# A change to a kernel

A Trainium2 kernel in raw Bass. Each change is traced through the code before it is run; then its result is given, and at the end why.

## The inputs

From the reference program:

~~~python
kernel_name = 'mk_adaln_d4_jaxref_r8_b19b7d'
~~~

The reference program's inputs, by name, type and shape:

~~~text
L0_attn_x: float32 [2, 1024, 128]
L0_attn_Wq: float32 [128, 128]
L0_attn_Wk: float32 [128, 128]
L0_attn_Wv: float32 [128, 128]
L0_attn_Wo: float32 [128, 128]
L0_attn_delta: float32 [128]
L0_attn_G1: float32 [128, 64]
L0_attn_G2: float32 [64, 128]
L0_attn_norm_w: float32 [128]
L0_ffn_w1_w: float32 [512, 128]
L0_ffn_w1_s: float32 [512]
L0_ffn_w2_w: float32 [512, 128]
L0_ffn_w2_s: float32 [512]
L0_ffn_h1_w: float32 [512, 512]
L0_ffn_h1_s: float32 [512]
L0_ffn_h2_w: float32 [512, 512]
L0_ffn_h2_s: float32 [512]
L0_ffn_w3_w: float32 [128, 512]
L0_ffn_w3_s: float32 [128]
L0_c: float32 [2, 128]
L0_wmod: float32 [128, 768]
L1_attn_Wq: float32 [128, 128]
L1_attn_Wk: float32 [128, 128]
L1_attn_Wv: float32 [128, 256]
L1_attn_Wg: float32 [128, 256]
L1_attn_gk_w1: float32 [128, 16]
L1_attn_gk_w2: float32 [16, 128]
L1_attn_gk_b2: float32 [128]
L1_attn_g_norm_w: float32 [64]
L1_attn_Wo: float32 [256, 128]
L1_ffn_W1: float32 [128, 512]
L1_ffn_b1: float32 [512]
L1_ffn_A1: float32 [3, 128, 8]
L1_ffn_B1: float32 [3, 8, 512]
L1_ffn_R1: float32 [128, 3]
L1_ffn_W2: float32 [512, 128]
L1_ffn_b2: float32 [128]
L1_ffn_A2: float32 [3, 512, 8]
L1_ffn_B2: float32 [3, 8, 128]
L1_ffn_R2: float32 [512, 3]
L1_c: float32 [2, 128]
L1_wmod: float32 [128, 768]
L2_attn_W_in: float32 [512, 128]
L2_attn_conv_w: float32 [256, 1, 4]
L2_attn_conv_b: float32 [256]
L2_attn_A_log: float32 [256, 16]
L2_attn_D: float32 [256]
L2_attn_W_out: float32 [128, 256]
L2_ffn_w1_w: float32 [512, 128]
L2_ffn_w1_s: float32 [512]
L2_ffn_w2_w: float32 [512, 128]
L2_ffn_w2_s: float32 [512]
L2_ffn_h1_w: float32 [512, 512]
L2_ffn_h1_s: float32 [512]
L2_ffn_h2_w: float32 [512, 512]
L2_ffn_h2_s: float32 [512]
L2_ffn_w3_w: float32 [128, 512]
L2_ffn_w3_s: float32 [128]
L2_c: float32 [2, 128]
L2_wmod: float32 [128, 768]
L3_attn_W_query: float32 [16, 128, 8]
L3_attn_W_key: float32 [16, 128, 8]
L3_attn_W_val: float32 [16, 128, 8]
L3_attn_W_out: float32 [16, 8, 128]
L3_ffn_Wqkv: float32 [6, 128, 3072]
L3_ffn_q_scale: float32 [6, 64]
L3_ffn_k_scale: float32 [6, 64]
L3_ffn_Wo: float32 [6, 1024, 128]
L3_ffn_ln_g: float32 [6, 128]
L3_ffn_ln_b: float32 [6, 128]
L3_ffn_W1: float32 [6, 128, 682]
L3_ffn_b1: float32 [6, 682]
L3_ffn_W2: float32 [6, 341, 128]
L3_ffn_b2: float32 [6, 128]
L3_c: float32 [2, 128]
L3_wmod: float32 [128, 768]
~~~

## The kernel

This version passes the check below. Parts that the changes do not touch are left out, as marked.

~~~python
from contextlib import ExitStack
import numpy as np
import concourse.bass as bass
from concourse import mybir
F32 = mybir.dt.float32
BF16 = mybir.dt.bfloat16
ALU = mybir.AluOpType
ACT = mybir.ActivationFunctionType
AX = mybir.AxisListType.X
P = 128
BATCH = 2
SEQ = 1024
TOK = BATCH * SEQ
TILES = TOK // P
BT = SEQ // P
BLK = 512
NBLK = TOK // BLK
# ... lines 18 to 27 left out
PACKS = {
    "const": [("ident", P), ("picks", P), ("band", 64), ("band0", 64), ("cT", 2 * LAYERS)],
    "mod": [("wmod", LAYERS * 6 * P)],
    "l0": [("wq", P), ("wk", P), ("wv", P), ("g1", 64), ("g2", P), ("wo", P), ("delta", 1), ("nw", 1)],
    "tern": [("w1", HID), ("w2", HID), ("h1", HB * HID), ("h2", HB * HID), ("w3", HB * P),
             ("s1", HB), ("s2", HB), ("sh1", HB), ("sh2", HB), ("s3", P)],
    "l1": [("wq", P), ("wk", P), ("wv", 256), ("wg", 256), ("gk1", 16), ("gk2", P), ("b2", 1), ("nw", 1),
           ("wo", 2 * P)],
    "mole": [("w1", HID), ("ar1", 27), ("b1", HID), ("w2", HB * (P + 27)), ("b2", P)],
    "l2": [("win", 512), ("cw", 8), ("cb", 2), ("alog", 32), ("d", 2), ("wout", 2 * P)],
    "l3": [("wq", P), ("wk", P), ("wv", P), ("wo", P)],
    "deep": [("wqkv", 3072), ("wo", 8 * P), ("w1", 682), ("w2", 3 * P), ("b1", 6), ("b2", 1),
# ... lines 40 to 44 left out
    at = 0
# ... lines 46 to 53 left out
    def __init__(self, arena, at=0):
        self.arena, self.at = arena, at
# ... lines 56 to 74 left out
def mod_tensor(nc, pe, m, s):
# ... lines 76 to 84 left out
    for l in range(LAYERS):
        for g, part in enumerate(GATES):
            for b in range(BATCH):
# ... lines 88 to 108 left out
    at = (l * 4 + 2 * sub + which) * 2 + b
    return m.modc[:, at:at + 1]
def gate_row(m, l, sub, b):
    at = (sub * 2 + b) * P
# ... lines 113 to 134 left out
def ln_tensor(nc, pe, m, s, k):
    for g in range(NBLK):
        pe.wait_ge(s["xn"], TILES * k + 4 * (g + 1))
        for t in range(4):
            last = nc.tensor.transpose(m.ps[:, g, t * P:(t + 1) * P], m.xn[:, 4 * g + t, :], m.ident)
        last.then_inc(s["turned"], 1)
def ln_scalar(nc, act, m, s, k, l, sub):
    for g in range(NBLK):
        b = g // (NBLK // BATCH)
# ... lines 144 to 148 left out
def add_gated(nc, dve, m, ps, t0, n, row, tmp):
    nc.vector.tensor_tensor(tmp, ps, row, ALU.mult)
    dve.drain()
    return nc.vector.tensor_tensor(m.x[:, t0:t0 + n, :], m.x[:, t0:t0 + n, :], tmp, ALU.add)
# ... lines 153 to 167 left out
    at = (FINE + 1) * BLOCK
# ... lines 169 to 171 left out
def gla_tensor(nc, pe, m, s, g):
    T = nc.tensor
# ... lines 174 to 220 left out
    for n in range(TILES):
# ... lines 222 to 229 left out
        if c < BT - 1:
            u = b * (BT - 1) + c
            pe.wait_ge(s["state"], u)
            T.transpose(m.ps[:, 7, 0:P], g.ks[:, quarter % 2, cols], m.ident).then_inc(s["kturned"], 1)
# ... lines 234 to 255 left out
    def turned(i):
        pe.wait_ge(s["o_norm"], 4 * (i + 1))
        for k in range(blocks):
            n = i * blocks + k
            if n >= 4:
                pe.wait_ge(s["oT"], n - 3)
            for t in range(4):
                last = T.transpose(m.ps[:, n % 4, t * P:(t + 1) * P], g.o[:, 4 * i + t, k * P:(k + 1) * P], m.ident)
            last.then_inc(s["o_turned"], 1)
    def projected(i):
        pe.wait_ge(s["oT"], blocks * (i + 1))
        for t in range(4):
            for k in range(blocks):
                last = T.matmul(m.ps[:, 4 + i, t * P:(t + 1) * P], g.oT[:, k, (4 * i + t) * P:(4 * i + t + 1) * P],
                                g.wo[:, k, :], start=k == 0, stop=k == blocks - 1)
        last.then_inc(s["y"], 1)
    turned(0)
    pe.wait_ge(s["o_read"], TILES)
    for i in range(1, NBLK):
        turned(i)
        projected(i - 1)
    projected(NBLK - 1)
# ... lines 278 to 281 left out
def gla_scalar(nc, act, m, s, g):
    A = nc.scalar.activation
# ... lines 284 to 286 left out
    def taken(kind):
        for n, (job, i) in enumerate(jobs):
# ... lines 289 to 293 left out
            if kind == "q":
                done = (A(g.qT[:, cols], bank, ACT.Silu) if g.layer == 0 else
                        A(g.qT[:, cols], bank, ACT.Copy, scale=g.qscale))
            elif kind == "k":
                done = (A(g.z[:, cols], bank, ACT.Identity, bias=g.zbias) if g.layer == 0 else
                        A(g.kT[:, cols], bank, ACT.Copy))
            elif kind == "low":
                done = A(g.lowT[:, cols], m.ps[0:g.low, n % 8, :], ACT.Copy)
            elif kind == "z":
                done = A(g.z[:, cols], bank, ACT.Identity, bias=g.zbias)
            elif kind == "v":
                done = A(g.v[:, i * per:(i + 1) * per, :], bank.rearrange("p (a b) -> p a b", a=per), ACT.Copy)
# ... lines 306 to 327 left out
    def picks(n, pair):
# ... lines 329 to 331 left out
        for lev in (FINE, FINE + 1):
            for key, query, size, at in level_blocks(lev):
                A(g.at[key:key + size, n % 2, heads, query:query + size], m.ps[key:key + size, bank:bank + 2, at:at + size],
                  ACT.Copy)
        act.wait_ge(s["masked"], 2 * job + 2)
        for k in range(0, P, BLOCK):
            last = A(g.at[k:k + BLOCK, n % 2, heads, k:k + BLOCK], g.block[k:k + BLOCK, job % 2, :, :], ACT.Copy)
# ... lines 339 to 376 left out
    for n in range(TILES):
# ... lines 378 to 382 left out
        if c < BT - 1:
            u = b * (BT - 1) + c
            act.wait_ge(s["kturned"], u + 1)
            A(g.ksT[:, :], m.ps[:, 7, 0:P], ACT.Copy).then_inc(s["kcopied"], 1)
# ... lines 387 to 401 left out
    for n in range(blocks * NBLK):
        i, k = divmod(n, blocks)
        act.wait_ge(s["o_turned"], n + 1)
        A(g.oT[:, k, i * BLK:(i + 1) * BLK], m.ps[:, n % 4, :], ACT.Identity,
          scale=g.nw).then_inc(s["oT"], 1)
def gla_vector(nc, dve, m, s, g):
    V = nc.vector
# ... lines 409 to 459 left out
    def normed(n):
        dve.wait_ge(s["rms"], n + 1)
        o3 = g.o[:, n, :].rearrange("p (a b) -> p a b", b=g.dv)
        V.tensor_tensor(o3, o3, spread(g.ms[:, n * g.heads:(n + 1) * g.heads], g.dv), ALU.mult).then_inc(s["o_norm"], 1)
# ... lines 464 to 470 left out
    for n in range(TILES):
# ... lines 472 to 503 left out
        if n >= 2:
            normed(n - 2)
# ... lines 506 to 516 left out
    normed(TILES - 2)
    normed(TILES - 1)
    for i in range(NBLK):
        dve.wait_ge(s["y"], i + 1)
        b = i // (NBLK // BATCH)
        add_gated(nc, dve, m, m.ps[:, 4 + i, :].rearrange("p (a b) -> p a b", a=4), 4 * i, 4,
# ... lines 523 to 530 left out
GLA_SEMS = ("proj", "proj_read", "soft", "diff", "exped", "level", "scored", "masked", "picked", "kturned",
            "kcopied", "update", "state", "o_made", "squared", "o_read", "ms", "rms", "o_norm", "o_turned", "oT", "y")
def gla_setup(m, layer):
# ... lines 534 to 548 left out
    g.wo = v("wo").rearrange("p (a b) -> p a b", b=P)
# ... lines 550 to 555 left out
    two = lambda: a.take(2 * SPAN4).rearrange("p (a b) -> p a b", a=2)
    g.es, g.qs, g.ks = two(), two(), two()
    at_at = a.at
    g.at = a.take(2 * g.heads * P).rearrange("p (a h b) -> p a h b", a=2, h=g.heads)
# ... lines 560 to 579 left out
    g.oT = late.take(g.vd // P * TOK).rearrange("p (a b) -> p a b", b=TOK)
    return g
def tern_tensor(nc, pe, m, s, f):
    T = nc.tensor
# ... lines 584 to 636 left out
def tern_vector(nc, dve, m, s, f):
# ... lines 638 to 644 left out
    for b in range(BATCH):
        nc.vector.tensor_tensor(f.row[:, b, :], f.s3, gate_row(m, f.layer, FFN, b), ALU.mult)
    dve.drain()
    for i in range(NBLK):
        dve.wait_ge(s["y"], f.done["y"] + i + 1)
        add_gated(nc, dve, m, m.ps[:, i, :].rearrange("p (a b) -> p a b", a=4), 4 * i, 4,
# ... lines 651 to 678 left out
def mole_tensor(nc, pe, m, s, f):
    T = nc.tensor
    pe.wait_ge(m.loaded["mole"], 16)
    for t in range(TILES):
        last = T.matmul(m.ps[:, 0, t * 32:t * 32 + 27], m.hT[:, t * P:(t + 1) * P], f.ar1, start=True, stop=True)
    last.then_inc(s["low"], 1)
    pe.wait_ge(s["gated"], 1)
    for i in range(NBLK):
        for t in range(4):
            last = T.transpose(m.ps[:, 1 + i, t * P:(t + 1) * P], f.zg[:, 4 * i + t, :], m.ident)
# ... lines 689 to 711 left out
    for i in range(NBLK):
        if i >= 2:
            pe.wait_ge(s["zT"], NBLK + i - 1)
        for t in range(4):
            last = T.transpose(m.ps[:, 6 + i % 2, t * P:(t + 1) * P], f.zg[:, 4 * i + t, :], m.ident)
# ... lines 717 to 725 left out
def mole_scalar(nc, act, m, s, f):
    for layer in range(2):
        act.wait_ge(s["logits"], layer + 1)
        nc.scalar.activation(f.lg[:, :, :], f.lg[:, :, :], ACT.Exp).then_inc(s["exped"], 1)
        for i in range(NBLK):
# ... lines 731 to 734 left out
            nc.scalar.activation(f.zT[:, i * BLK:(i + 1) * BLK], m.ps[:, bank, :], ACT.Copy).then_inc(s["zT"], 1)
# ... lines 736 to 741 left out
def mole_vector(nc, dve, m, s, f):
    V = nc.vector
# ... lines 744 to 777 left out
    for bank in range(6):
# ... lines 779 to 782 left out
        add_gated(nc, dve, m, wide[:, :, 0:P], tiles[0], n, repeat(gate_row(m, 1, FFN, bank // 3), n),
# ... lines 784 to 801 left out
def ssm_tensor(nc, pe, m, s, f):
    T = nc.tensor
# ... lines 804 to 813 left out
    def projected(j, t):
        return T.matmul(m.ps[:, t // 4, (t % 4) * P:(t % 4 + 1) * P], f.y[:, j, t * P:(t + 1) * P], f.wout[:, j, :],
                        start=j == 0 and t % 4 == 0, stop=j == INB - 1, skip_group_check=True)
    for j in range(INB):
        for st in range(STATES):
            k = j * STATES + st
            for i in range(NBLK):
                pe.wait_ge(s["scanned"], 2 * k + i // 2 + 1)
                last = T.matmul(m.ps[:, 4 * j + i, :], m.ident, f.h[:, k % 2, i * BLK:(i + 1) * BLK], start=st == 0,
                                stop=st == STATES - 1)
            last.then_inc(s["summed"], 1)
            if j == 1 and st >= 2:
                if st == 2:
                    pe.wait_ge(s["mixed"], NBLK)
                for t in range((st - 2) * TILES // (STATES - 2), (st - 1) * TILES // (STATES - 2)):
                    projected(0, t)
    for i in range(NBLK):
        pe.wait_ge(s["mixed"], NBLK + i + 1)
        for t in range(4 * i, 4 * i + 4):
            last = projected(1, t)
        last.then_inc(s["out"], 1)
def ssm_scalar(nc, act, m, s, f):
    A = nc.scalar.activation
    n = 0
    for j in SSM_ORDER:
        for i in range(NBLK):
            act.wait_ge(s["proj"], n + 1)
            if j < INB:
                b, half = divmod(i, 2)
                at = TAPS - 1 + half * BLK
                done = A(f.xs[:, j, b, at:at + BLK], m.ps[:, n % 8, :], ACT.Copy)
# ... lines 845 to 879 left out
def ssm_vector(nc, dve, m, s, f):
    V = nc.vector
    V.memset(f.xs[:, :, :, 0:TAPS - 1], 0.0)
    dve.drain()
    for j in range(INB):
        dve.wait_ge(s["proj_read"], (j + 1) * NBLK)
        acc = f.acc[:, j, :].rearrange("p (b t) -> p b t", b=BATCH)
        V.tensor_scalar(acc, f.xs[:, j, :, 0:SEQ], f.cw[:, j, 0:1], None, ALU.mult)
        for tap in range(1, TAPS):
            dve.drain()
            last = V.scalar_tensor_tensor(acc, f.xs[:, j, :, tap:tap + SEQ], f.cw[:, j, tap:tap + 1], acc, ALU.mult,
                                          ALU.add)
        last.then_inc(s["conv"], 1)
    def delta(j):
        dve.wait_ge(s["soft"], 2 * j + 2)
        if j == 0:
            V.tensor_scalar(f.arate[:, :], f.arate[:, :], -1.0, None, ALU.mult)
        V.scalar_tensor_tensor(f.dt[:, j, :], f.xc[:, j, :], 0.0, f.dt[:, j, :], ALU.max, ALU.add).then_inc(s["delta"], 1)
    def mix(j):
        dve.wait_ge(s["summed"], (j + 1) * STATES)
        for i in range(NBLK):
            cols = slice(i * BLK, (i + 1) * BLK)
            y = f.y[:, j, cols]
            V.tensor_tensor(y, m.ps[:, 4 * j + i, :], f.res[:, j, cols], ALU.mult)
            dve.drain()
            V.scalar_tensor_tensor(y, y, f.d[:, j:j + 1], f.xc[:, j, cols], ALU.add, ALU.mult).then_inc(s["mixed"], 1)
    dve.wait_ge(s["soft"], 1)
    V.tensor_tensor(f.bx[:, 0, :], f.xc[:, 0, :], f.xc[:, 0, :], ALU.mult)
    delta(0)
    for k in range(INB * STATES):
        j = k // STATES
        if k == 12:
            delta(1)
        if k == STATES + 1:
            mix(0)
        dve.wait_ge(s["decayed"], k + 1)
        if k >= 2:
            dve.wait_ge(s["summed"], k - 1)
        for b in range(BATCH):
            half = slice(b * SEQ, (b + 1) * SEQ)
            V.tensor_tensor_scan(f.h[:, k % 2, half], f.decay[:, k % 2, half], f.bx[:, j, half], 0.0, ALU.mult,
                                 ALU.add).then_inc(s["scanned"], 1)
    mix(1)
    for i in range(NBLK):
        dve.wait_ge(s["out"], i + 1)
        add_gated(nc, dve, m, m.ps[:, i, :].rearrange("p (a b) -> p a b", a=4), 4 * i, 4,
                  repeat(gate_row(m, 2, ATTN, i // 2), 4), f.tmp[:, i % 2, :].rearrange("p (a b) -> p a b", a=4))
SSM_SEMS = ("proj", "proj_read", "conv", "soft", "delta", "decayed", "scanned", "summed", "mixed", "out")
def ssm_setup(m):
    f = Memory()
    v = lambda name: view(m.packs["l2"], "l2", name)
    f.win, f.cb, f.d, f.alog = v("win"), v("cb"), v("d"), v("alog")
    f.cw = v("cw").rearrange("p (a b) -> p a b", a=INB)
    f.wout = v("wout").rearrange("p (a b) -> p a b", a=INB)
    a = Carver(m.arena)
    two = lambda n: a.take(2 * n).rearrange("p (a b) -> p a b", a=2)
    f.xs = a.take(INB * BATCH * (SEQ + TAPS - 1)).rearrange("p (a b t) -> p a b t", a=INB, b=BATCH)
    f.res, f.xc, f.dt, f.bx, f.decay, f.h = (two(TOK) for _ in range(6))
    f.acc, f.y = f.bx, f.dt
    f.arate = a.take(INB * STATES)
    f.tmp = f.decay[:, 0, 0:2 * BLK].rearrange("p (a b) -> p a b", a=2)
    return f
HEADS, KD = 16, 8
PAIRS = BATCH * HEADS
STACK = 9 * KD
MAX_AT = 96
RING = 4
ROUNDS = PAIRS // RING
S_JOBS = 2 * BT + 1
LEAD = 2
def pair_at(r, par, ahead=0):
    return r + (par + ahead) // RING, (par + ahead) % RING
def pair_steps(eng, step):
    for par in range(RING):
        step(0, par, par == 0, False)
    with eng.Fori(1, ROUNDS - 1) as r:
        for par in range(RING):
            step(r, par, False, False)
    for par in range(RING):
        step(ROUNDS - 1, par, False, par >= RING - LEAD)
# ... lines 960 to 965 stand in the diff
    for n, (kind, b, half) in enumerate(HEAD_JOBS):
        i = 2 * b + half
        if n >= 8:
            pe.wait_ge(s["subtracted"], (n - 8) // 2 + 1)
        if kind < 2:
            last = T.matmul(m.ps[:, n % 8, :], (f.wq, f.wk)[kind], m.hT[:, i * BLK:(i + 1) * BLK], start=True, stop=True)
        else:
            for t in range(4):
                last = T.matmul(m.ps[:, n % 8, t * P:(t + 1) * P], m.hT[:, (4 * i + t) * P:(4 * i + t + 1) * P], f.wv,
                                start=True, stop=True)
        last.then_inc(s["proj"], 1)
    pe.wait_ge(s["subtracted"], 8)
    pe.wait_ge(s["v_read"], 4)
    def scores_job(r, par, j):
        n = RING * r + par
        job = n * S_JOBS + j
        bank = (par + j) % 2
        if j == 0:
            pe.wait_ge(s["stack"][par], 16 * 6 * (r + 1))
        if not isinstance(job, int) or job >= 2:
            pe.wait_ge(s["s_read"], job - 1)
        if j < 2 * BT:
            T.matmul(m.ps[:, bank, :], f.qst[par][0:MAX_AT, (j // 2) * P:(j // 2 + 1) * P],
                     f.kst[par][0:MAX_AT, (j % 2) * BLK:(j % 2 + 1) * BLK], start=True, stop=True)\
                .then_inc(s["s_made"], 1)
        else:
            pe.wait_ge(s["maxima"], n + 1)
            T.transpose(m.ps[0:BT, bank, 0:P], f.mcol[:, :], m.ident).then_inc(s["s_made"], 1)
    def exponents(r, par, kt):
        n = RING * r + par
        if kt == 0:
            pe.wait_ge(s["mrow"][par % 2], 16 * (2 * r + par // 2 + 1))
        job = n * BT + kt
        if not isinstance(job, int) or job >= 2:
            pe.wait_ge(s["exped"], job - 1)
        for half in range(2):
            last = T.matmul(m.ps[:, 2 + 2 * (kt % 2) + half, :], f.kst[par][:, kt * P:(kt + 1) * P],
                            f.qst[par][:, half * BLK:(half + 1) * BLK], start=True, stop=True)
        last.then_inc(s["st_made"], 1)
    def values(r, par, kt):
        n = RING * r + par
        pe.wait_ge(s["exped"], n * BT + kt + 1)
        if kt == 0:
            pe.wait_ge(s["vcopied"], n + 1)
            if not isinstance(n, int) or n >= 2:
                pe.wait_ge(s["o_read"], n - 1)
        for g in range(4):
            last = T.matmul(m.ps[32 * g:32 * g + 32, 6 + par % 2, 0:QUARTER], f.vst[par][:, kt, :],
                            f.prob[:, kt, g * QUARTER:(g + 1) * QUARTER], start=kt == 0, stop=kt == BT - 1,
                            skip_group_check=True)
        if kt == BT - 1:
            last.then_inc(s["pv"], 1)
    def turn(r, par):
        n = RING * r + par
        pe.wait_ge(s["osum"], n + 1)
        for j in range(2):
            last = T.transpose(m.ps[:, 6 + par % 2, QUARTER + j * P:QUARTER + (j + 1) * P], f.osum[par % 2][:, j * P:(j + 1) * P], m.ident)
        last.then_inc(s["o_turned"], 1)
    def step(r, par, first, last):
        ahead = pair_at(r, par, LEAD)
        before = pair_at(r, par, -1)
        for kt in range(BT):
            exponents(r, par, kt)
            if kt >= 2:
                values(r, par, kt - 2)
            elif not first:
                values(*before, kt + BT - 2)
            if kt == 0 and not first and not (last and par == RING - 1):
                scores_job(*pair_at(r, par, LEAD - 1), 2 * BT)
            if not last:
                scores_job(*ahead, 2 * kt)
# ... lines 1037 to 1042 stand in the diff
    pair_steps(pe, step)
# ... lines 1044 to 1061 stand in the diff
        return m.ps[:, n % 8:n % 8 + 2, :]
    for b in range(BATCH):
        at = 6 * b
        for a in range(2):
            act.wait_ge(s["proj"], at + 2 * a + 2)
            A(f.parts[a][b][:, 0, :].rearrange("p (a b) -> p a b", a=2), two_banks(at + 2 * a), ACT.Copy)\
                .then_inc(s["rounded"], 1)
        for a in range(2):
            act.wait_ge(s["subtracted"], 4 * b + a + 1)
            A(f.parts[a][b][:, 1, :], f.rest[a], ACT.Copy).then_inc(s["rounded"], 1)
        for half in range(2):
            act.wait_ge(s["proj"], at + 5 + half)
            A(f.v[:, b, :, 4 * half:4 * half + 4, :].rearrange("p h t v -> p t h v"),
              m.ps[:, (at + 4 + half) % 8, :].rearrange("p (t h v) -> p t h v", t=4, h=HEADS), ACT.Copy)\
                .then_inc(s["v_read"], 1)
    def collect(r, par):
        n = RING * r + par
        act.wait_ge(s["pv"], n + 1)
        if not isinstance(n, int) or n >= 2:
            act.wait_ge(s["o_turned"], n - 1)
        A(f.osum[par % 2], m.ps[:, 6 + par % 2, 0:QUARTER], ACT.Copy).then_inc(s["osum"], 1)
    def place(r, par):
        n = RING * r + par
        act.wait_ge(s["o_turned"], n + 1)
        A(f.all[:, bass.ds(n * (BT * WIDTH), BT * WIDTH)].rearrange("p (g j v) -> p g j v", j=2, v=WIDTH),
          m.ps[:, 6 + par % 2, QUARTER:2 * QUARTER].rearrange("p (j g v) -> p g j v", j=2, g=4)[:, :, :, 0:WIDTH], ACT.Copy)\
            .then_inc(s["o_read"], 1)
    def step(r, par, first, last):
        n = RING * r + par
        for kt in range(BT):
            act.wait_ge(s["st_made"], n * BT + kt + 1)
            slot = 2 + 2 * (kt % 2)
            A(f.prob[:, kt, :].rearrange("p (a b) -> p a b", a=2), m.ps[:, slot:slot + 2, :], ACT.Exp,
              scale=float(KD) ** -0.5).then_inc(s["exped"], 1)
            if kt == 3 and not first:
                collect(*pair_at(r, par, -1))
            if kt == 6 and not first:
                place(*pair_at(r, par, -1))
# ... lines 1100 to 1114 stand in the diff
            at = (6 * b + 2 * a) % 8
            dve.wait_ge(s["rounded"], 4 * b + a + 1)
            if b > 0:
                dve.drain()
            V.tensor_tensor(f.rest[a].rearrange("p (a b) -> p a b", a=2), m.ps[:, at:at + 2, :],
                            f.parts[a][b][:, 0, :].rearrange("p (a b) -> p a b", a=2), ALU.subtract).then_inc(s["subtracted"], 1)
        for a in range(2):
            dve.wait_ge(s["rounded"], 4 * b + a + 3)
            V.tensor_tensor(f.parts[a][b][:, 2, :], f.rest[a], f.parts[a][b][:, 1, :], ALU.subtract).then_inc(s["subtracted"], 1)
    def row_max(r, par, j):
        n = RING * r + par
        dve.wait_ge(s["s_made"], n * S_JOBS + j + 1)
        V.tensor_reduce(f.mp[:, j:j + 1], m.ps[:, (par + j) % 2, :], AX, ALU.max).then_inc(s["s_read"], 1)
    def maxima(r, par):
        n = RING * r + par
        dve.drain()
        mp = f.mp[:, :].rearrange("p (a b) -> p a b", b=2)
        V.tensor_tensor(f.mcol[:, :], mp[:, :, 0], mp[:, :, 1], ALU.max).then_inc(s["maxima"], 1)
        dve.wait_ge(s["s_made"], n * S_JOBS + S_JOBS)
        if not isinstance(n, int) or n >= 1:
            dve.wait_ge(s["mparts"], n)
        V.tensor_scalar(f.mneg[:, :], m.ps[0:BT, par % 2, 0:P], -1.0, None, ALU.mult).then_inc(s["s_read"], 1)
        dve.drain().then_inc(s["mneg"], 1)
    def step(r, par, first, last):
        if not last:
            ahead = pair_at(r, par, LEAD)
            for j in range(2 * BT):
                row_max(*ahead, j)
            maxima(*ahead)
    for n in range(LEAD):
        for j in range(2 * BT):
# ... lines 1146 to 1152 stand in the diff
        V.reciprocal(f.recip[b].rearrange("p (t h) -> p t h", t=BT), got[:, :, :, KD])
        dve.drain()
        for t in range(BT):
# ... lines 1156 to 1165 stand in the diff
        nc.gpsimd.memset(f.vst[par][:, :, :], 0.0)
# ... lines 1167 to 1172 stand in the diff
        n = RING * r + par
        if not isinstance(r, int) or r >= 1:
            pool.wait_ge(s["pv"], n - RING + 1)
        nc.gpsimd.tensor_copy(f.vst[par][:, :, 0:KD],
                              f.vflat[:, bass.ds(n * (BT * KD), BT * KD)].rearrange("p (a b) -> p a b", b=KD))\
            .then_inc(s["vcopied"], 1)
    def split(r, par):
        G = nc.gpsimd
        n = RING * r + par
        pool.wait_ge(s["mneg"], n + 1)
        if not isinstance(n, int) or n >= 1:
            pool.wait_ge(s["mstored"], 16 * n)
        G.tensor_tensor(f.mparts[:, 0, :], f.mneg[:, :], f.zeros, ALU.add)
        pool.drain()
        G.tensor_tensor(f.mneg[:, :], f.mneg[:, :], f.mparts[:, 0, :], ALU.subtract)
        pool.drain()
        G.tensor_copy(f.mparts[:, 1, :], f.mneg[:, :])
        pool.drain()
        G.tensor_tensor(f.mparts[:, 2, :], f.mneg[:, :], f.mparts[:, 1, :], ALU.subtract).then_inc(s["mparts"], 1)
    def step(r, par, first, last):
        if not isinstance(r, int) or 1 <= RING * r + par <= PAIRS - RING:
            pair(*pair_at(r, par, RING - 1))
        if not last:
            split(*pair_at(r, par, LEAD))
    for par in range(RING):
        pair(0, par)
    for n in range(LEAD):
        split(0, n)
    pair_steps(pool, step)
def mha_sync(nc, sp, m, s, f):
    def regroup(b):
        rows = slice(b * HEADS, (b + 1) * HEADS)
        for part, (made, before) in enumerate((("rounded", 0), ("rounded", 2), ("subtracted", 2))):
            for a, dst in enumerate((f.scr_q, f.scr_k)):
                sp.wait_ge(s[made], 4 * b + before + a + 1)
                for at in ((part, part + 3) if a == 0 and part < 2 else (part,)):
                    sp.dma_start(dst[rows, at, :, :].rearrange("n k t -> n k t"), f.parts[a][b][:, part, :])\
                        .then_inc(s["grouped"], 16)
    def stacks(r, par):
        n = RING * r + par
        if not isinstance(r, int) or r >= 1:
            sp.wait_ge(s["pv"], n - RING + 1)
        q_rows = f.scr_q.rearrange("n p k t -> (n p k) t")
        k_rows = f.scr_k.rearrange("n p k t -> (n p k) t")
        for a in range(3):
            at = slice(a * 3 * KD, (a + 1) * 3 * KD)
            sp.dma_start(f.qst[par][at, :], q_rows[bass.ds(n * (5 * KD) + a * KD, 3 * KD), :])\
                .then_inc(s["stack"][par], 16)
            sp.dma_start(f.kst[par][at, :], k_rows[bass.ds(n * (3 * KD), 3 * KD), :]).then_inc(s["stack"][par], 16)
    def maxima(r, par):
        n = RING * r + par
        sp.wait_ge(s["mparts"], n + 1)
        sp.dma_start(f.scr_m[par].rearrange("s (q t) -> q s t", q=BT), f.mparts[:, :, :]).then_inc(s["mstored"], 16)
        sp.wait_ge(s["mstored"], 16 * n + 16)
        sp.dma_start(f.qst[par][MAX_AT:MAX_AT + 3, :], f.scr_m[par]).then_inc(s["mrow"][par % 2], 16)
    def step(r, par, first, last):
        ahead = pair_at(r, par, LEAD + 1)
        if not isinstance(r, int) or RING * r + par + LEAD + 1 < PAIRS:
            stacks(*ahead)
        if not last:
            maxima(*pair_at(r, par, LEAD))
# ... lines 1234 to 1239 stand in the diff
        maxima(0, n)
    sp.wait_ge(s["grouped"], 2 * 8 * 16)
    pair_steps(sp, step)
MHA_SEMS = ("proj", "rounded", "subtracted", "v_read", "grouped", "stack0", "stack1", "stack2", "stack3", "s_made",
            "s_read", "maxima", "mneg", "mparts", "mstored", "mrow0", "mrow1", "st_made", "exped", "vcopied", "pv", "osum",
            "o_turned", "o_read", "normed", "flat", "oT", "y")
def mha_setup(m):
    f = Memory()
    nc = m.d["nc"]
    v = lambda name: view(m.packs["l3"], "l3", name)
    f.wq, f.wk, f.wv, f.wo = v("wq"), v("wk"), v("wv"), v("wo")
    f.scr_q = nc.dram_tensor("scr_q", (PAIRS, 5, KD, SEQ), BF16).ap()
    f.scr_k = nc.dram_tensor("scr_k", (PAIRS, 3, KD, SEQ), BF16).ap()
    f.scr_m = nc.dram_tensor("scr_m", (RING, 3, SEQ), BF16).ap()
    a = Carver(m.arena, DEEP_AT // 2)
    f.qst = [a.bf16(SEQ) for _ in range(RING)]
    f.kst = [a.bf16(SEQ) for _ in range(RING)]
    f.vst = [a.take(BT * 32).rearrange("p (a b) -> p a b", b=32) for _ in range(RING)]
    f.vflat = a.take(TOK)
    f.v = f.vflat.rearrange("p (b h t v) -> p b h t v", b=BATCH, h=HEADS, t=BT)
    f.osum = [a.take(QUARTER) for _ in range(2)]
    f.mp, f.mcol = a.take(2 * BT), a.take(BT)
    f.mneg, f.zeros = a.take(P)[0:BT, :], a.take(P)[0:BT, :]
    f.mparts = a.bf16(3 * P + 128)[0:BT, 0:3 * P].rearrange("p (s t) -> p s t", s=3)
    f.all = a.take(PAIRS * BT * WIDTH)
    f.prob = a.take(BT * SEQ).rearrange("p (a b) -> p a b", a=BT)
    early = Carver(m.arena, a.at)
    f.parts = [[early.bf16(3 * SEQ).rearrange("p (s t) -> p s t", s=3) for _ in range(BATCH)] for _ in range(2)]
    f.rest = [early.take(SEQ) for _ in range(2)]
    late = Carver(m.arena, a.at)
    f.recip = [late.take(P) for _ in range(BATCH)]
    f.o = [late.take(SEQ).rearrange("p (t f) -> p t f", t=BT) for _ in range(BATCH)]
    f.oT = [late.take(SEQ) for _ in range(BATCH)]
    f.tmp = late.take(2 * BLK).rearrange("p (a b) -> p a b", a=2)
    return f
DH = 64
LH = 16
INNER = LH * DH
QB = INNER // P
WIN = 32
WINS = P // WIN
HALF = P // 2
SPAN = 2 * WIN
KEYS = WIN + P
FRONT = WIN + 1
GROUP = 4
NORM_SHIFT = 2.0 ** 20
GUARD = 1e-24
FF = 341
FF_ROWS = [P, P, FF - 2 * P]
HALVES = DEPTH * BATCH
VISITS = HALVES * BT
BLOCKS = VISITS // 4
Q_AT, K_AT = 2, 0
V_AT = 2
PROB_AT = 0
HEADS_AT = 6
START_V = 4
def deep_at(t):
    h, c = divmod(t, BT)
    rnd, b = divmod(h, BATCH)
    return h, c, rnd, b
def v_moves(t):
    return sum(4 + (u % BT != 0) for u in range(t % 2, t + 1, 2))
def deep_tensor(nc, pe, m, s, f):
    T = nc.tensor
    pe.wait_ge(s["ready"], 1)
    def project(t, at, j, rows):
        w = f.w[deep_at(t)[2] % 2]
        for half in range(2):
            last = T.matmul(m.ps[0:rows.stop - rows.start, at + half, :], f.xs[t % 2][:, rows],
                            w.wqkv[:, j * INNER + half * BLK:j * INNER + (half + 1) * BLK], start=True, stop=True)
        return last
    def queries(t):
        if t % (BATCH * BT) == 0:
            rnd = deep_at(t)[2]
            pe.wait_ge(s["weights"][rnd % 2], 16 * (rnd // 2 + 1))
        project(t, Q_AT, 0, slice(WIN, KEYS)).then_inc(s["qk_made"], 1)
    def keys(t):
        project(t, K_AT, 1, slice(WIN, KEYS)).then_inc(s["qk_made"], 1)
    def values(t, at):
        project(t, at, 2, slice(WIN, KEYS)).then_inc(s["v_made"], 1)
    def turn(src, k0, bank):
        for i in range(4):
            last = T.transpose(m.ps[:, bank, i * P:(i + 1) * P], src[:, (k0 + i) * P:(k0 + i + 1) * P], m.ident)
# ... lines 1325 to 1343 left out
    def probs(j):
        for i in range(GROUP):
            last = T.transpose(m.ps[:, PROB_AT + j, i * P:(i + 1) * P], f.flat_prob[:, 4 * j + i, :], m.ident)
# ... lines 1347 to 1358 left out
    def outputs(t):
        w = f.w[deep_at(t)[2] % 2]
        for k in range(QB):
            last = T.matmul(m.ps[:, 6, 0:P], w.wo[:, k, :], f.oT[:, k, :], start=k == 0, stop=k == QB - 1)
# ... lines 1363 to 1369 left out
        at = gate * FF + k * P
# ... lines 1371 to 1399 left out
    def ffn_taken(t):
# ... lines 1401 to 1411 left out
        elif r == 3 and q >= 1:
            if q >= 2:
                pe.wait_ge(s["added"], q - 1)
# ... lines 1415 to 1437 left out
    def visit(t):
# ... lines 1439 to 1444 left out
        if behind:
            pe.wait_ge(s["normed"], 2 * t)
# ... lines 1447 to 1484 left out
        pe.wait_ge(s["normed"], 2 * t + 1)
# ... lines 1486 to 1489 left out
    def end(t):
        pe.wait_ge(s["exped"], 4 * t + 4)
        pe.wait_ge(s["p_copied"], 2 * t + 1)
        pe.wait_ge(s["normed"], 2 * t + 2)
# ... lines 1494 to 1500 left out
    def final(i, bank):
        for t in range(4 * i, 4 * i + 4):
            b, c = divmod(t, BT)
            last = T.transpose(m.ps[:, bank, (t % 4) * P:(t % 4 + 1) * P],
                               f.xa[:, b, FRONT + c * P:FRONT + (c + 1) * P], m.ident)
# ... lines 1506 to 1510 left out
    pe.wait_ge(s["added"], n - 1)
# ... lines 1512 to 1531 left out
    pe.wait_ge(s["added"], n)
# ... lines 1533 to 1541 left out
    pe.wait_ge(s["added"], n + 1)
    final(3, 1)
def deep_scalar(nc, act, m, s, f):
    A = nc.scalar.activation
    act.wait_ge(s["ready"], 1)
    def wide(at, rows=P):
# ... lines 1548 to 1556 left out
    def stage(t):
        h, c, rnd, b = deep_at(t)
        if h >= BATCH and c % 4 == 0:
            act.wait_ge(s["added"], t // 4 - 2 * BATCH + 1)
        to = f.xs[t % 2]
        A(to[0:64, :], f.xa[0:64, b, 1 + c * P:1 + c * P + KEYS], ACT.Copy)
        A(to[64:P, :], f.xa[64:P, b, c * P:c * P + KEYS], ACT.Copy)
# ... lines 1564 to 1567 left out
        A(ss, ss, ACT.Ln, scale=NORM_SHIFT)
        act.drain()
        A(ss, ss, ACT.Exp, scale=-0.5).then_inc(s["rnorm"], 1)
    def turned(t):
        kT = f.kT[t % 2]
        before = repeat(f.xa[:, 0, 0:WIN], QB) if t % BT == 0 else f.kT[1 - t % 2][:, :, P:KEYS]
        A(kT[:, :, 0:WIN], before, ACT.Copy)
        act.wait_ge(s["qk_turned"], 2 * t + 1)
        A(kT[:, :, WIN:KEYS], m.ps[:, 4:6, :].rearrange("p a (i b) -> p (a i) b", b=P), ACT.Copy)
        act.wait_ge(s["qk_turned"], 2 * t + 2)
        A(f.qT, m.ps[:, 6:8, :].rearrange("p a (i b) -> p (a i) b", b=P), ACT.Copy).then_inc(s["turned"], 1)
# ... lines 1579 to 1585 left out
        A(f.dev, f.dev, ACT.Exp, scale=-0.5).then_inc(s["rstd"], 1)
# ... lines 1587 to 1597 left out
    def start():
        act.wait_ge(s["weights"][0], 16)
        A(f.spare, f.eps, ACT.Copy)
# ... lines 1601 to 1609 left out
    def visit(t):
# ... lines 1611 to 1646 left out
        for e in range(2):
            for u in range(2):
                to, got = f.turned_probs(0, e, u)
                last = A(to, got, ACT.Copy)
# ... lines 1651 to 1662 left out
def deep_vector(nc, dve, m, s, f):
    V = nc.vector
    for x in (f.xa, f.xb):
        V.memset(x[:, :, 0:FRONT], 0.0)
    V.tensor_copy(f.xa[:, :, FRONT:FRONT + SEQ], m.hT[:, :].rearrange("p (b t) -> p b t", b=BATCH))
# ... lines 1668 to 1673 left out
    V.tensor_scalar(f.centre, m.ident, -1.0 / P, None, ALU.add)
# ... lines 1675 to 1694 left out
    def rotate_queries(t):
        if t % (BATCH * BT) == 0:
# ... lines 1697 to 1723 left out
    def copy_heads(t):
        dve.wait_ge(s["heads"], t + 1)
        V.tensor_copy(f.oT, m.ps[:, 6:8, :].rearrange("p a (i b) -> p (a i) b", b=P)).then_inc(s["o_copied"], 1)
# ... lines 1727 to 1745 left out
    def add_second(n, bank):
        w, b = f.w[n // 4 % 2], n // 2 % BATCH
        here = slice(FRONT + n % 2 * BLK, FRONT + (n % 2 + 1) * BLK)
        dve.wait_ge(s["filled"], f.fills["second", n, 0])
        V.scalar_tensor_tensor(f.xa[:, b, here], m.ps[:, bank, :], w.b2, f.xb[:, b, here], ALU.add, ALU.add)\
            .then_inc(s["added"], 1)
# ... lines 1752 to 1817 left out
    def final(i, bank):
        dve.wait_ge(s["final"], i + 1)
        add_gated(nc, dve, m, m.ps[:, bank, :].rearrange("p (a b) -> p a b", a=4), 4 * i, 4,
# ... lines 1821 to 1844 left out
def deep_gpsimd(nc, pool, m, s, f):
    G = nc.gpsimd
    pool.wait_ge(s["ready"], 1)
    def normalise(t, j):
        pool.wait_ge(s["recip"], 2 * t + j + 1)
        here = f.prob[:, 8 * j:8 * j + 8, :]
        G.tensor_tensor(here, here, spread(f.rsum[t % 2][:, 8 * j:8 * j + 8], SPAN), ALU.mult).then_inc(s["normed"], 1)
# ... lines 1852 to 1867 left out
    def shift(n):
        b, at = n // 2 % BATCH, FRONT + n % 2 * BLK
# ... lines 1870 to 1915 left out
def deep_sync(nc, sp, m, s, f):
# ... lines 1917 to 1935 left out
    for t in range(VISITS):
# ... lines 1937 to 1940 left out
        if b == 0 and c == BT - 1 and 0 < rnd and rnd + 1 < DEPTH:
            sp.wait_ge(s["added"], 4 * rnd)
# ... lines 1943 to 1945 left out
DEEP_SEMS = ("rotary", "weights0", "weights1", "ready", "staged", "tables", "qk_made", "products", "q_squared", "k_squared",
             "sumsq", "rnorm", "rotated", "qk_turned", "turned", "scored", "maxima", "exped", "p_made", "p_copied", "v_made",
             "v_copied", "v_spread0", "v_spread1", "heads", "normed", "recip", "o_copied", "y", "added_y", "shifted", "filled", "c_read", "rstd", "hn",
             "g_copied", "gelu", "glu", "added", "final")
def deep_setup(m):
# ... lines 1951 to 1956 left out
    for buf in f.wbuf:
# ... lines 1958 to 1960 left out
        w.wo = view(buf, "deep", "wo").rearrange("p (a b) -> p a b", a=QB)
# ... lines 1962 to 1964 left out
    f.xa, f.xb = (old.take(BATCH * (FRONT + SEQ)).rearrange("p (b t) -> p b t", b=BATCH) for _ in range(2))
    f.oT = old.take(INNER).rearrange("p (a b) -> p a b", b=P)
# ... lines 1967 to 2002 left out
def build(nc, d, out):
    with ExitStack() as ctx:
# ... lines 2005 to 2010 left out
        m.ps = ctx.enter_context(nc.psum_tensor("ps", [P, 8, BLK], F32))
# ... lines 2012 to 2023 left out
        m.ident = view(m.packs["const"], "const", "ident")
# ... lines 2025 to 2161 left out
    seen = (i >= WIN) | ((j <= i + WIN) & (j >= i))
# ... lines 2163 to 2167 left out
def kernel(**inputs):
# ... lines 2169 to 2172 left out
    arrays = {
        "const": pack("const", {"ident": np.eye(P, dtype=np.float32), "picks": picks, "band": band, "band0": band0,
# ... lines 2175 to 2179 left out
        "l0": pack("l0", {"wq": i["L0_attn_Wq"], "wk": i["L0_attn_Wk"], "wv": i["L0_attn_Wv"],
                          "g1": i["L0_attn_G1"], "g2": i["L0_attn_G2"], "wo": i["L0_attn_Wo"],
                          "delta": col(i["L0_attn_delta"]), "nw": col(i["L0_attn_norm_w"])}),
        "l1": pack("l1", {"wq": i["L1_attn_Wq"], "wk": i["L1_attn_Wk"], "wv": i["L1_attn_Wv"],
                          "wg": i["L1_attn_Wg"], "gk1": i["L1_attn_gk_w1"], "gk2": i["L1_attn_gk_w2"],
                          "b2": col(i["L1_attn_gk_b2"]),
                          "nw": col(np.concatenate([i["L1_attn_g_norm_w"]] * 2)), "wo": by_rows(i["L1_attn_Wo"])}),
# ... lines 2187 to 2197 left out
        "l3": pack("l3", {"wq": i["L3_attn_W_query"].transpose(1, 0, 2).reshape(P, P),
                          "wk": i["L3_attn_W_key"].transpose(1, 0, 2).reshape(P, P),
                          "wv": i["L3_attn_W_val"].transpose(1, 0, 2).reshape(P, P),
                          "wo": i["L3_attn_W_out"].reshape(P, P)}),
# ... lines 2202 to 2211 left out
    arrays["deep"] = np.stack([pack("deep", {
        "wqkv": g("Wqkv")[r], "wo": by_rows(g("Wo")[r]), "w1": g("W1")[r], "w2": by_rows(g("W2")[r]),
# ... lines 2214 to 2220 left out
    out = nc.dram_tensor("out", (BATCH, SEQ, P), F32, kind="ExternalOutput").ap()
# ... lines 2222 to 2224 left out
~~~

## The check

Each version is built for the chip and then run in the instruction-level simulator with its race detector on. The run must end, and the outputs must be finite and agree with the reference within bounds. A version can fail by a data race, a semaphore race, a deadlock, NaN or inf, wrong values, a read of memory that it has not written, or a refusal by the build. The simulator fills memory that was never written with NaN and refuses most reads of bytes that still belong to an earlier tile.

## Change 1, to the kernel above

~~~diff
--- before.py
+++ after.py
@@ -960,6 +960,7 @@
 HEAD_JOBS = [(kind, b, half) for b in range(BATCH) for kind in range(3) for half in range(2)]
 QUARTER = SEQ // 4
 WIDTH = KD + 1
+MHA_OUT = (0, 1, 6, 7)
 def mha_tensor(nc, pe, m, s, f):
     T = nc.tensor
     pe.wait_ge(m.loaded["l3"], 16)
@@ -1037,6 +1038,24 @@
                 scores_job(*ahead, 2 * kt + 1)
             if kt == 5 and not first:
                 turn(*before)
+            if last and par == RING - 1:
+                if kt == 1:
+                    flat(0)
+                if kt == 4:
+                    projected(0)
+    def flat(b):
+        pe.wait_ge(s["normed"], b + 1)
+        pe.wait_ge(s["s_read"], PAIRS * S_JOBS)
+        for t in range(BT):
+            out = T.transpose(m.ps[:, 2 * b + t // 4, (t % 4) * P:(t % 4 + 1) * P], f.o[b][:, t, :], m.ident)
+        out.then_inc(s["flat"], 1)
+    def projected(b):
+        pe.wait_ge(s["oT"], b + 1)
+        for t in range(BT):
+            out = T.matmul(m.ps[:, MHA_OUT[2 * b + t // 4], (t % 4) * P:(t % 4 + 1) * P], f.oT[b][:, t * P:(t + 1) * P],
+                           f.wo, start=True, stop=True)
+            if t % 4 == 3:
+                out.then_inc(s["y"], 1)
     for n in range(LEAD):
         for j in range(S_JOBS):
             scores_job(0, n, j)
@@ -1044,18 +1063,8 @@
     for kt in range(BT - 2, BT):
         values(ROUNDS - 1, RING - 1, kt)
     turn(ROUNDS - 1, RING - 1)
-    for b in range(BATCH):
-        pe.wait_ge(s["normed"], b + 1)
-        for t in range(BT):
-            last = T.transpose(m.ps[:, 2 * b + t // 4, (t % 4) * P:(t % 4 + 1) * P], f.o[b][:, t, :], m.ident)
-        last.then_inc(s["flat"], 1)
-    for b in range(BATCH):
-        pe.wait_ge(s["oT"], b + 1)
-        for t in range(BT):
-            last = T.matmul(m.ps[:, 4 + 2 * b + t // 4, (t % 4) * P:(t % 4 + 1) * P], f.oT[b][:, t * P:(t + 1) * P], f.wo,
-                            start=True, stop=True)
-            if t % 4 == 3:
-                last.then_inc(s["y"], 1)
+    flat(1)
+    projected(1)
 def mha_scalar(nc, act, m, s, f):
     A = nc.scalar.activation
     def two_banks(n):
@@ -1100,15 +1109,13 @@
     pair_steps(act, step)
     collect(ROUNDS - 1, RING - 1)
     place(ROUNDS - 1, RING - 1)
-    for b in range(BATCH):
-        act.wait_ge(s["flat"], b + 1)
-        A(f.oT[b].rearrange("p (a b) -> p a b", a=2), m.ps[:, 2 * b:2 * b + 2, :], ACT.Copy).then_inc(s["oT"], 1)
+    act.wait_ge(s["flat"], BATCH)
+    A(f.oT[1].rearrange("p (a b) -> p a b", a=2), m.ps[:, 2:4, :], ACT.Copy).then_inc(s["oT"], 1)
 def mha_vector(nc, dve, m, s, f):
     V = nc.vector
-    for par in range(RING):
-        V.memset(f.kst[par][64:96, :], 0.0)
-        V.memset(f.qst[par][64:P, :], 0.0)
-        V.memset(f.kst[par][96:P, :], 1.0)
+    V.memset(f.kst[0][64:96, :], 0.0)
+    V.memset(f.qst[0][64:P, :], 0.0)
+    V.memset(f.kst[0][96:P, :], 1.0)
     dve.drain()
     for b in range(BATCH):
         for a in range(2):
@@ -1146,7 +1153,7 @@
             row_max(0, n, j)
         maxima(0, n)
     pair_steps(dve, step)
-    for b in range(BATCH):
+    def normed(b):
         dve.wait_ge(s["o_read"], HEADS * (b + 1))
         got = f.all[:, b * HEADS * BT * WIDTH:(b + 1) * HEADS * BT * WIDTH]\
             .rearrange("p (h t v) -> p t h v", h=HEADS, v=WIDTH)
@@ -1156,10 +1163,18 @@
             last = V.tensor_tensor(f.o[b][:, t, :].rearrange("p (h v) -> p h v", v=KD), got[:, t, :, 0:KD],
                                    spread(f.recip[b][:, t * HEADS:(t + 1) * HEADS], KD), ALU.mult)
         last.then_inc(s["normed"], 1)
-    for i in range(NBLK):
+    def added(i):
         dve.wait_ge(s["y"], i + 1)
-        add_gated(nc, dve, m, m.ps[:, 4 + i, :].rearrange("p (a b) -> p a b", a=4), 4 * i, 4,
+        add_gated(nc, dve, m, m.ps[:, MHA_OUT[i], :].rearrange("p (a b) -> p a b", a=4), 4 * i, 4,
                   repeat(gate_row(m, 3, ATTN, i // 2), 4), f.tmp[:, i % 2, :].rearrange("p (a b) -> p a b", a=4))
+    normed(0)
+    dve.wait_ge(s["flat"], 1)
+    V.tensor_copy(f.oT[0].rearrange("p (a b) -> p a b", a=2), m.ps[:, 0:2, :]).then_inc(s["oT"], 1)
+    added(0)
+    added(1)
+    normed(1)
+    added(2)
+    added(3)
 def mha_gpsimd(nc, pool, m, s, f):
     nc.gpsimd.memset(f.zeros, 0.0)
     for par in range(RING):
@@ -1167,6 +1182,15 @@
     pool.drain()
     for par in range(RING):
         nc.gpsimd.memset(f.vst[par][:, :, KD:KD + 1], 1.0)
+    pool.drain()
+    for par in range(1, RING):
+        nc.gpsimd.memset(f.kst[par][64:96, :], 0.0)
+    pool.drain()
+    for par in range(1, RING):
+        nc.gpsimd.memset(f.qst[par][64:P, :], 0.0)
+    pool.drain()
+    for par in range(1, RING):
+        nc.gpsimd.memset(f.kst[par][96:P, :], 1.0)
     pool.drain()
     pool.wait_ge(s["v_read"], 4)
     def pair(r, par):
@@ -1234,6 +1258,8 @@
     regroup(0)
     sp.wait_ge(s["grouped"], 8 * 16)
     for n in range(LEAD + 1):
+        if n:
+            sp.wait_ge(s["vcopied"], n + 1)
         stacks(0, n)
     regroup(1)
     for n in range(LEAD):
~~~

### Trace

1. The hunks in order.
 - `MHA_OUT = (0, 1, 6, 7)`: PSUM banks of the output projection, formerly 4 to 7.
 - `mha_tensor` step: new closures `flat(b)` and `projected(b)`. Batch 0 runs inside the last step at `kt == 1` and `kt == 4`. Banks 0,1 (flat 0 and projected 0), 2,3 (flat 1), 6,7 (projected 1). Semaphores normed, s_read, flat, oT, y.
 - `mha_tensor` tail: the old loops become `flat(1)`, `projected(1)`.
 - `mha_scalar` tail: only `f.oT[1]` is copied, after flat reaches 2.
 - `mha_vector` head: memsets of `kst`/`qst` kept for ring slot 0 only.
 - `mha_vector` tail: normed(0), copy to `f.oT[0]`, added(0), added(1), normed(1), added(2), added(3).
 - `mha_gpsimd`: memsets of `kst`/`qst` slots 1 to 3.
 - `mha_sync`: waits on vcopied before stacks(0,1) and stacks(0,2).

2. Names. `flat` and `projected` are defined after `step` but before `pair_steps(pe, step)`, so the closures are bound when called. `last and par == RING - 1` is true only in the unrolled final round, since the Fori body passes False and the final round passes `par >= RING - LEAD`, true for 2 and 3. With PAIRS = 32 and ROUNDS = 8, the only hit is pair 31. Both calls happen once.

3. Does `s_read >= PAIRS * S_JOBS` = 32 * 17 = 544 come true? The Vector engine increments 16 times in `row_max` and once in `maxima` per pair: 17 * 32 = 544. Two pairs come from the prologue, and steps 0 to 29 bring pairs 2 to 31, because steps 30 and 31 have last true. Exactly 544.

4. Do all these scores get made before the PE reaches flat(0)? Pair 31's jobs 0 to 15 are issued in step 29 (`ahead` = 31). Job 16 of pair 31 is issued in step 30 at `kt == 0`, through `pair_at(r, par, LEAD - 1)` with the guard excluding only par 3. So the Vector loop can finish without anything from step 31. Its `mparts` wait is for n = 31, met by the Pool's split of pair 30. No cycle here.

5. The new handshake. Vector: `normed(0)` waits o_read >= 16, which place(15) brings, far back. Then normed = 1. The PE at pair 31, kt 1, runs flat(0) and raises flat to 1. The Vector engine copies banks 0:2 into `f.oT[0]` and raises oT to 1. The PE at kt 4 runs projected(0) and raises y to 1 and 2; added(0) and added(1) follow. None of the Vector's waits here need work after kt 4. While the PE stalls at kt 4, Scalar waits on `st_made` and owes the Vector nothing for batch 0. Then normed(1) waits o_read >= 32, given by place(31), which needs only `turn(31)`, issued by the PE before flat(1). No deadlock.

6. Is bank 0 or 1 still in use when flat(0) writes? Scores use `(par + j) % 2`; the last Vector read of either is counted in the 544, and the PE issues no scores job in step 31. Exponents use 2 to 5, values and turns 6 and 7. projected(0) overwrites banks 0,1 only after oT >= 1, whose increment sits on the Vector copy that read them. Each read of banks 0,1 by added waits y on the last matmul of that bank: t = 3 and t = 7. The second bank is still being written while the first is read, but these are different banks, which the Trainium skill's PSUM page lets two engines touch at once.

7. flat(1) writes banks 2,3. Could Scalar still read them for Exp? flat(1) waits normed >= 2, which follows o_read 32, and place(31) stands on Scalar behind every Exp, each of whose completions the PE also met through `exped` in values. Closed. projected(1) writes 6 and 7: the last readers are place(30) and place(31), both inside o_read 32. added(2) and added(3) read `MHA_OUT[2]`, `MHA_OUT[3]` = 6, 7, matching `MHA_OUT[2 * b + t // 4]`.

8. oT is now incremented by two engines. Can Scalar's increment meet the PE's wait for 1? Scalar waits flat >= 2; the second flat is on PE work issued after projected(0), which itself waited oT >= 1. So Vector's increment always precedes Scalar's, with an ordering chain. Likewise flat 1 and 2 come from the PE in order. No semaphore race.

9. The `late` carve (`recip`, `o`, `oT`, `tmp`) overlays `early` (`parts`, `rest`), and is now used while pair 31 is live. Does anything still touch `parts`? Only the head phase and the regroup DMAs; sync waits `grouped` 256 before the step loop, and place(15) depends on stacks issued after that. `f.prob` and `f.all` lie below `a.at`, so they are outside the overlay. `f.all` columns of batch 0 end at pair 15; Scalar writes pairs 16 and up meanwhile. Disjoint.

10. Vector hazards. added(2) reuses `tmp[:, 0]` after added(0) read it on the same engine, with added(1), normed(1) and drains between. `f.oT[0]` from PSUM by `tensor_copy` is legal: one PSUM input, fp32 four-byte elements. `m.x` is touched by added alone in the printed mha code. The next sublayer's hand-over is left out.

11. Memsets moved to Pool. Writers afterwards: stack DMAs fill rows 0 to 71 of `qst`/`kst`, overlapping memset rows 64 to 71. Slot 0: Vector memset and drain precede `subtracted`, which regroup waits on before stacks(0,0). Slots 1 and 2: sync waits vcopied 2 and 3; vcopied is raised only in `pair`, after all memsets and their `pool.drain()`. Slot 3: stacks(0,3) comes in sync's step 0, behind the same waits in program order. So no DMA precedes a memset. PE reads of rows 72 to 127 are ordered by `stack[par]` through those DMAs; the maxima rows 96 to 98 are DMA-written later still, and the values match the removed lines (0, 0, 1). Pool touches SBUF only, at starts 64 and 96.

12. Do the vcopied waits hang the sync engine? vcopied needs v_read 4, which needs projections of batch 1, gated by `subtracted` up to 2, and the rounded/subtracted exchange between Scalar and Vector. None of it waits on a DMA of `mha_sync` or on regroup(1). Closed.

13. Do Pool's earlier writes into `kst`/`qst` meet a previous sublayer's use of those bytes? The entry ordering is in left-out lines; Pool already writes `vst` in the same arena at that point, but what stood under each range is not printed. A small residue.

14. Weighing: waits, counts and banks agree, and no fault was found. The riskiest new access is flat(0) overwriting the score banks 0,1 during pair 31, closed by `pe.wait_ge(s["s_read"], PAIRS * S_JOBS)`; the moved memsets are closed by `sp.wait_ge(s["vcopied"], n + 1)`. The forecast is a pass.

Verdict before the run: it passes the check (chance of passing: 90 in 100).

### Result

The version passed the check. It also gave the right result on a Trainium2 chip.

## Why change 1 passed

A near version failed with a data race:

~~~text
RaceCondition: Serialization hazard (Pool instruction with Q7 core 4 writing SBUF partitions 64-79 then Pool instruction with Q7 core 0 writing SBUF partitions 64-79): the earlier instruction is Pool instruction #135 and engine Pool is only synchronized with Pool instructions through #131 when the current instruction issues; two Q7 cores both reading, or both writing, the same 16 SBUF partitions at the same time can corrupt data and hang the Pool engine (seen on trn2 hardware). Make the Pool engine wait for the earlier instruction's completion before it issues the current one.
Earlier instruction:
[cut]
~~~

From that version to this one:

~~~diff
--- before.py
+++ after.py
@@ -1183,7 +1183,12 @@
     for par in range(RING):
         nc.gpsimd.memset(f.vst[par][:, :, KD:KD + 1], 1.0)
+    pool.drain()
     for par in range(1, RING):
         nc.gpsimd.memset(f.kst[par][64:96, :], 0.0)
+    pool.drain()
+    for par in range(1, RING):
         nc.gpsimd.memset(f.qst[par][64:P, :], 0.0)
+    pool.drain()
+    for par in range(1, RING):
         nc.gpsimd.memset(f.kst[par][96:P, :], 1.0)
     pool.drain()
~~~

The riskiest place is the new run of Pool memsets, whose start partition changes. The rule comes from the message: two Q7 cores must not both write (or both read) the same 16 SBUF partitions at once, even at different bytes. The GPSIMD skill page adds that consecutive Pool instructions are no barrier between cores.

Cores are counted from the operand's start. `nc.gpsimd.memset(f.vst[par][:, :, KD:KD + 1], 1.0)` starts at 0, so core 4 writes partitions 64-79. `nc.gpsimd.memset(f.kst[par][64:96, :], 0.0)` starts at 64, so core 0 writes them.

The near version had no `pool.drain()` between these two, and its message gives exactly core 4 then core 0 on 64-79. Instruction #135 is likely the last `vst` memset of ones. The first added drain closes that pair.

The third added drain closes the same kind of clash: `f.qst[par][64:P, :]` puts core 2 on 96-111, while `f.kst[par][96:P, :]` puts core 0 there. Removing that drain alone was not run. The second separates two memsets that both start at 64, where each block keeps its core; by this rule it is not needed, and its removal was not run. The final drain covers the step to `tensor_copy` at start 0.

The trace in hindsight. The forecast was right. Steps 3 to 8 and 11 carried it: the count of 544, the bank reuse, the `oT` order and the `vcopied` waits all recount correctly.



The gap is in step 11. It notes "at starts 64 and 96" and the drains before `pair`, but never asks which Q7 core writes which partitions, so the drains between the memsets were credited only with ordering Pool against the DMAs. The near version shows that they decide the case.

Step 13 and the hand-over in step 10 rested on left-out lines; the pass shows no race there in the simulator, and the right chip result agrees without proving it.

To carry over. When memsets are moved to Pool, work out for each Pool instruction, against every earlier one and not only its neighbour, which Q7 core serves each 16 partitions, counting from the operand's start, and check for a `pool.drain()` or a wait between the two wherever the core changes, even if the bytes differ.
